# A change to a kernel

A Trainium2 kernel in raw Bass. Each change is traced through the code before it is run; then its result is given, and at the end why.

## The inputs

The reference program's inputs, by name, type and shape:

~~~text
x: float32 [64, 32, 512]
ctx_512: float32 [64, 257, 256]
L0_xattn_Wq: float32 [512, 512]
L0_xattn_Wkv: float32 [1024, 256]
L0_xattn_Wo: float32 [512, 512]
L0_attn_wq: float32 [512, 512]
L0_attn_w_down: float32 [512, 256]
L0_attn_wk_up: float32 [256, 512]
L0_attn_wv_up: float32 [256, 512]
L0_attn_wo: float32 [512, 512]
L0_ffn_Wr: float32 [512, 8]
L0_ffn_W1: float32 [8, 512, 768]
L0_ffn_W2: float32 [8, 768, 512]
L0_ffn_W3: float32 [8, 512, 768]
~~~

## The kernel

This version passes the check below. Parts that the changes do not touch are left out, as marked.

~~~python
from contextlib import ExitStack
import numpy as np
import concourse.bass as bass
from concourse import mybir
from concourse.alu_op_type import AluOpType as ALU
F32 = mybir.dt.float32
F32R = mybir.dt.float32r
I32 = mybir.dt.int32
U32 = mybir.dt.uint32
ACT = mybir.ActivationFunctionType
AX_X = mybir.AxisListType.X
P = 128
# ... lines 13 to 37 left out
def block_constants(nc, ctx, no_token, n_tok, tiles):
# ... lines 39 to 41 left out
    with nc.Block() as block:
        @block.gpsimd
        def _(pool):
# ... lines 45 to 49 left out
            for n, row in enumerate((0, 4, 8, 12)):
# ... lines 51 to 55 left out
            tiles.constants(pool)
            pool.wait_ge(s, 9)
    return ident, quad_mask
def cross_attention(nc, x_in, ctx_in, Wq, Wkv, Wo, x_res, ident, quad_mask, vlast_dram, spare,
                    spare_x, ahead, beside):
    n_tile = x_res.shape[1]
# ... lines 62 to 69 left out
    CH = 2
    LAST = CH * P
    assert NK == LAST + 1
    assert LAST_ROWS == BT * NQ
    assert n_tile % 2 == 0 and n_tile >= 6
    KW = LAST + 2
    SCALE = HD ** -0.5
    with ExitStack() as ctx:
        def sb(name, shape, dt=F32):
            return ctx.enter_context(nc.sbuf_tensor(name, shape, dt))
        def sem(name):
            return ctx.enter_context(nc.semaphore(name))
# ... lines 82 to 121 left out
        with ExitStack() as setup:
            def sbs(name, shape, dt=F32):
                return setup.enter_context(nc.sbuf_tensor(name, shape, dt))
# ... lines 125 to 149 left out
            with nc.Block() as block:
# ... lines 151 to 173 left out
                def _(pe):
                    for n, (load, blocks, _dst, width) in enumerate(jobs):
# ... lines 176 to 180 left out
                        for o, src in enumerate(blocks):
# ... lines 182 to 189 left out
                def _(act):
                    for n, (_load, blocks, (hi, _lo), width) in enumerate(jobs):
# ... lines 192 to 196 left out
                def _(dve):
# ... lines 198 to 200 left out
                    for n, (_load, blocks, (hi, lo), width) in enumerate(jobs[:n_split]):
# ... lines 202 to 214 left out
        PL = sb("PL", [LAST_ROWS, NQ, BT, HD])
        OT_hi, OT_lo = sb("OT_hi", [P, NQ, P], F32R), sb("OT_lo", [P, NQ, P], F32R)
        carrier = sb("xa_carrier", [P, 1])
# ... lines 218 to 240 left out
        with nc.Block() as block:
# ... lines 242 to 264 left out
            def _(pe):
                def turn_z(s, j, i):
                    pe.wait_ge(z_got[j], 16 * i + 16)
                    for k in range(KL):
                        for c in range(CH):
                            at = (k * CH + c) * P
                            mm = pe.transpose(bank_z[:, at:at + P], z_in[j][:, c, k * P:(k + 1) * P], ident[:])
# ... lines 272 to 540 left out
                dve.wait_ge(v_OP, n_tile)
            @block.gpsimd
            def _(pool):
                def last_key(s):
                    need(pool, pe_S, 4 * s)
                    for dst, src in ((zT_hi, zl_hi), (zT_lo, zl_lo)):
                        op = pool.tensor_copy(dst[:, :, LAST], src[:, :, bass.ds(s, 1)].rearrange("p k o -> p (k o)"))
                    op.then_inc(g_L, 1)
                def split_z(s, j, i):
                    pool.wait_ge(z_got[j], 16 * i + 16)
                    need(pool, pe_U, s)
                    pool.tensor_tensor(carrier[:], mhalf[:], mhalf[:], ALU.add)
                    pool.tensor_copy(zn_hi[:], z_in[j]).then_inc(g_Zh, 1)
                    pool.wait_ge(g_Zh, s + 1)
                    pool.tensor_tensor(zn_lo[:], z_in[j], zn_hi[:].bitcast(F32), ALU.subtract).then_inc(g_Z, 1)
                rstd_of(pool, 1)
                last_key(0)
                def tile(i, u, first, last, more):
                    for j in range(BT):
                        s = BT * i + j
                        if not (last and j == BT - 1):
                            last_key(s + 1)
                            pool.wait_ge(v_QK, s + 2)
                        split_z(s, j, i)
                        if j == 0 and more:
                            rstd_of(pool, i + 2)
                by_pair(pool, tile)
class Steps:
    def __init__(self, sem, names):
        self.sem, self.names, self.next = sem, names.split(), 0
    def done(self, op, name):
        assert self.names[self.next] == name, (name, self.names[self.next])
        self.next = (self.next + 1) % len(self.names)
        return op.then_inc(self.sem, 1)
    def wait(self, eng, i, name):
        need(eng, self.sem, len(self.names) * i + self.names.index(name) + 1)
def statistics(dve, steps, i, suffix, x, st6, mv, waiter):
    dve.memset(waiter[:], 0.0)
    steps.done(dve.bn_stats(st6[:], x), "stats" + suffix)
    steps.wait(dve, i, "stats" + suffix)
    dve.memset(waiter[:], 0.0)
    steps.done(dve.bn_aggr(mv[:], st6[:]), "aggr" + suffix)
    steps.wait(dve, i, "aggr" + suffix)
    steps.done(dve.tensor_scalar(mv[:, 1:2], mv[:, 1:2], EPS, None, ALU.add), "eps" + suffix)
def normalise(dve, steps, pool_steps, i, suffix, x, mv, rstd, out):
    pool_steps.wait(dve, i, "rstd" + suffix)
    steps.done(dve.tensor_scalar(out[:], x, mv[:, 0:1], rstd[:], ALU.subtract, ALU.mult), "xn" + suffix)
class SelfAttentionWeights:
    def __init__(self, nc, ctx, later, wq, w_down, wk_up, wv_up, wo, Wr, rope):
        def sb(name, shape):
            return ctx.enter_context(nc.sbuf_tensor(name, shape, F32))
        def rows(name, w):
            return sb(name, [P, w.shape[0] // P, w.shape[1]])
        def within(t, w):
            return t.rearrange("p (k c) -> p k c", c=w.shape[1])
        self.q, self.o = (within(slot.w13[:].rearrange("p a k c -> p (a k c)"), w) for slot, w in zip(later, (wq, wo)))
        self.k, self.v = (within(slot.w2[:].rearrange("p b c -> p (b c)"), w) for slot, w in zip(later, (wk_up, wv_up)))
        self.down = rows("sa_down", w_down)
        self.router = rows("sa_wr", Wr)
        self.rope = sb("rope_t", [P, 2, rope.shape[1] // 2])
        self.got = ctx.enter_context(nc.semaphore("sa_w_got"))
        self.loads = [(dst, src.rearrange("(k p) c -> p k c", p=P)) for dst, src in (
            (self.q, wq), (self.down[:], w_down), (self.k, wk_up), (self.v, wv_up), (self.o, wo), (self.router[:], Wr))]
        self.loads.append((self.rope[:], rope.rearrange("p (a d) -> p a d", a=2)))
    def load(self, sp):
        for dst, src in self.loads:
            sp.dma_start(dst, src).then_inc(self.got, 16)
    def wait(self, eng):
        eng.wait_ge(self.got, 16 * len(self.loads))
def self_attention_and_routing(nc, w, zeroed, first_tile, sent, late_group, x_res, ident, xs_dram, out_dram, slot_val,
                               val, idx, count, region, Tlen):
    n_tile, C = x_res.shape[1], x_res.shape[2]
    E = w.router.shape[2]
    L = w.down.shape[2]
    KC, KL, NQ, HD, BT = C // P, L // P, C // P, 32, P // Tlen
    NH = C // HD
    SCALE = HD ** -0.5
    assert HD == Tlen
    LEAD = 2
    groups = [(0, 4), (4, 4), (8, 4), (12, 2), (14, 1), (15, 1)]
# ... lines 621 to 626 stand in the diff
        def steps(name, names):
            return Steps(ctx.enter_context(nc.semaphore(name)), names)
        Wdown, Wg, rope_t = w.down, w.router, w.rope
        Wq_hi, Wq_lo = sb("sa_wq_hi", [P, KC, C], F32R), sb("sa_wq_lo", [P, KC, C], F32R)
        Wk_hi, Wk_lo = sb("sa_wk_hi", [P, KL, C], F32R), sb("sa_wk_lo", [P, KL, C], F32R)
        Wv_hi, Wv_lo = sb("sa_wv_hi", [P, KL, C], F32R), sb("sa_wv_lo", [P, KL, C], F32R)
        Wo_hi, Wo_lo = sb("sa_wo_hi", [P, KC, C], F32R), sb("sa_wo_lo", [P, KC, C], F32R)
        split_weights = [(w.q, Wq_hi, Wq_lo), (w.k, Wk_hi, Wk_lo), (w.v, Wv_hi, Wv_lo), (w.o, Wo_hi, Wo_lo)]
        below = sb("below", [P, P])
        ones = sb("ones", [P, P])
        rank8 = sb("rank8", [P, E])
        start8 = sb("start8", [P, E])
        mhalf = sb("sa_mhalf", [P, 1])
        xn, xnT = sb("sa_xn", [P, C]), sb("sa_xnT", [P, KC, P])
        xT_hi, xT_lo = sb("sa_xT_hi", [P, KC, P], F32R), sb("sa_xT_lo", [P, KC, P], F32R)
        latT_hi, latT_lo = sb("latT_hi", [P, KL, P], F32R), sb("latT_lo", [P, KL, P], F32R)
        qraw, kraw = sb("qraw", [P, C]), sb("kraw", [P, C])
        part_cos, part_sin = sb("part_cos", [P, C]), sb("part_sin", [P, C])
        qr, kr = sb("qr", [P, C]), sb("kr", [P, C])
        Qt, Kt = sb("Qt", [P, NH, Tlen]), sb("Kt", [P, NH, Tlen])
        Vt = sb("Vt", [P, LEAD, C])
        Ex, Pm, Pt = sb("Ex", [P, NH, Tlen]), sb("Pm", [P, C]), sb("Pt", [P, NH, Tlen])
        mx, sm, ri = sb("mx", [P, NH]), sb("sm", [P, NH]), sb("ri", [P, NH])
        OT_hi, OT_lo = sb("sa_OT_hi", [P, NQ, P], F32R), sb("sa_OT_lo", [P, NQ, P], F32R)
        xn2, xn2T = sb("xn2", [P, C]), sb("xn2T", [P, KC, P])
        st6, mv, rstd = sb("sa_st6", [P, 6]), sb("sa_mv", [P, 2]), sb("sa_rstd", [P, 1])
        st6b, mvb, rstdb = sb("sb_st6", [P, 6]), sb("sb_mv", [P, 2]), sb("sb_rstd", [P, 1])
        waiter, carrier = sb("sa_waiter", [P, 1]), sb("sa_carrier", [P, n_tile])
        most = max(n for _, n in groups)
        lg = [sb(f"lg{n}", [P, most, E]) for n in range(2)]
        cand = sb("cand", [P, most, E])
        top, best = sb("top", [P, 2, most]), sb("best", [P, 2, most])
        both = [sb(f"both{g}", [P, n + 1, E]) for g, (_at, n) in enumerate(groups)]
        prior = [sb(f"prior{g}", [P, n + 1, E]) for g, (_at, n) in enumerate(groups)]
        dl, ex = sb("dl", [P, most]), sb("ex", [P, 2, most])
        dest, prod = sb("dest", [P, most, E]), sb("prod", [P, most, 2, E])
        pick_all = sb("pick_all", [P, n_tile, 2 * E])
        rows = sb("rows", [P, most, 2])
        share = val[:, :, :, 1].bitcast(F32)
        b_turn, b_qo, b_lat, b_v = (ctx.enter_context(nc.psum_tensor(f"sa_bank{i}", [P, 512], F32)) for i in range(4))
        b_pv = ctx.enter_context(nc.psum_tensor("sa_pv", [P, BT, 512], F32))
        b_s = b_pv[:, 0, :]
        c_set = ctx.enter_context(nc.semaphore("sa_c_set"))
        w_hi, w_lo = ctx.enter_context(nc.semaphore("sa_w_hi")), ctx.enter_context(nc.semaphore("sa_w_lo"))
        n_early = groups[1][0] + groups[1][1]
        sent_early = ctx.enter_context(nc.semaphore("early_tokens_sent"))
        stored = ctx.enter_context(nc.semaphore("rows_stored"))
        kept = ctx.enter_context(nc.semaphore("residual_stored"))
        summed = ctx.enter_context(nc.semaphore("prior_summed"))
        pX, pQ, pL, pK, pV = (steps(n, "done") for n in ("pX", "pQ", "pL", "pK", "pV"))
        pS, pPV, pO, pX2, pG, pR = (steps(n, "done") for n in ("pS", "pPV", "pO", "pX2", "pG", "pR"))
        aX, aH, aQ, aL, aK, aV = (steps(n, "done") for n in ("aX", "aH", "aQ", "aL", "aK", "aV"))
        aE, aO, aX2, aW = (steps(n, "done") for n in ("aE", "aO", "aX2", "aW"))
        vN, vN2 = steps("vN", "stats aggr eps xn"), steps("vN2", "stats aggr eps xn")
        vH, vL, vT = steps("vH", "lo"), steps("vL", "lat"), steps("vT", "qt kt")
        vB = steps("vB", "mx sub sum rec prob pt")
        vO, vA, vG = steps("vO", "ov"), steps("vA", "add"), steps("vG", "lg")
        vR = steps("vR", "top0 eq0 cand0 best0 oh0 less top1 eq1 cand1 best1 oh1 both dl prior e1 w0 w1 dest cnt prod pos idx")
        gN, gN2 = steps("gN", "rstd"), steps("gN2", "rstd")
        gA = steps("gA", "q1 q2 qr k1 k2 kr")
        def has(i):
            return i < n_tile
        def flat(t):
            return t[:].rearrange("p k c -> p (k c)")
        def chunks(b, n=C):
            return b[:, 0:n].rearrange("p (k q) -> p k q", q=P)
        with nc.Block() as block:
            @block.sync
            def _(sp):
                n_tok = n_tile * P
                xs_t = xs_dram[0:n_tok, :].rearrange("(i p) c -> i p c", p=P)
                out_t = out_dram.rearrange("(i p) c -> i p c", p=P)
                for i in range(n_tile):
                    vA.wait(sp, i, "add")
                    sp.dma_start(out_t[i], x_res[:, i, :]).then_inc(kept, 16)
                    if i == 0:
                        sp.dma_start(xs_dram[n_tok:n_tok + 1, :], x_res[0:1, 0, :]).then_inc(kept, 16)
                    vN2.wait(sp, i, "xn")
                    sp.dma_start(xs_t[i], xn2[:]).then_inc(stored, 16)
                    if i == n_early + 2:
                        sp.wait_ge(w_hi, 4)
                        sp.wait_ge(w_lo, 4)
                        first_tile.load_weights(sp)
                    if i == n_tile - 3:
                        sp.wait_ge(stored, 16 * (i + 1))
                        sp.wait_ge(sent_early, 32 * n_early)
                        first_tile.load_places(sp)
# ... lines 714 to 716 left out
            def _(pe):
# ... lines 718 to 754 left out
                def scores(i):
# ... lines 756 to 761 left out
                    pS.done(mm, "done")
# ... lines 763 to 789 left out
                def ranks(g):
                    at, n = groups[g]
                    vR.wait(pe, g, "both")
                    last = at + n + LEAD + 1
                    if has(last):
                        aV.wait(pe, last, "done")
                    aX2.wait(pe, min(at + n, n_tile - 2) if g < len(groups) - 1 else n_tile - 1, "done")
# ... lines 797 to 848 left out
                ranks(len(groups) - 2)
                turn_again(n_tile - 1)
                gate(n_tile - 1)
                ranks(len(groups) - 1)
            @block.scalar
            def _(act):
# ... lines 855 to 886 left out
                def gate(g):
                    n = groups[g][1]
# ... lines 889 to 932 left out
                gate(len(groups) - 2)
                turned_again(n_tile - 1)
                gate(len(groups) - 1)
            @block.vector
            def _(dve):
# ... lines 938 to 963 left out
                def turn_heads(i):
                    pS.wait(dve, i - 1, "done")
# ... lines 966 to 969 left out
                def softmax_start(i):
                    s = b_s.rearrange("p (h k) -> p h k", k=Tlen)
                    pS.wait(dve, i, "done")
# ... lines 973 to 994 left out
                    vA.done(dve.tensor_tensor(x_res[:, i, :], b_qo[:], x_res[:, i, :], ALU.add), "add")
                    vA.wait(dve, i, "add")
                def logits(i):
                    g = group_of[i]
                    pG.wait(dve, i, "done")
                    vG.done(dve.tensor_copy(lg[g % 2][:, i - groups[g][0], :], b_lat[:, 0:E]), "lg")
                def choose(g):
                    at, n = groups[g]
                    picked = pick_all[:, at:at + n, :].rearrange("p t (c e) -> p t c e", c=2)
# ... lines 1004 to 1007 left out
                    vG.wait(dve, at + n - 1, "lg")
# ... lines 1009 to 1025 left out
                    for t in range(n):
                        if t:
                            dve.wait_ge(summed, sum(m - 1 for _, m in groups[:g]) + t)
# ... lines 1029 to 1032 left out
                def place(g):
                    at, n = groups[g]
                    tiles = slice(at, at + n)
                    picked = pick_all[:, tiles, :].rearrange("p t (c e) -> p t c e", c=2)
# ... lines 1037 to 1039 left out
                    vR.done(dve.reciprocal(share[:, tiles, 0], ex[:, 1, 0:n]), "w0")
                    vR.wait(dve, g, "w0")
                    vR.done(dve.tensor_tensor(share[:, tiles, 1], ex[:, 0, 0:n], share[:, tiles, 0], ALU.mult), "w1")
                    pR.wait(dve, g, "done")
                    vR.done(dve.tensor_tensor(dest[:, 0:n, :], b_v[:, 0:n * E].rearrange("p (t e) -> p t e", e=E),
                                              count[:].unsqueeze(1).to_broadcast([P, n, E]), ALU.add), "dest")
                    vR.wait(dve, g, "dest")
                    vR.done(dve.tensor_tensor(count[:], b_v[:, n * E:(n + 1) * E], count[:], ALU.add), "cnt")
# ... lines 1048 to 1052 left out
                    vR.done(dve.tensor_copy(idx[:, tiles, :], rows[:, 0:n, :]), "idx")
# ... lines 1054 to 1073 left out
                for i in range(n_tile):
# ... lines 1075 to 1086 left out
                        turn_heads(i + 1)
                    attended(i)
                    if has(i + LEAD + 1):
                        low(i + LEAD + 1)
                    if has(i + LEAD + 2):
                        normalise(i + LEAD + 2)
                    if i - 2 in ends:
                        place(ends[i - 2])
                        if ends[i - 2] == 1:
                            vR.wait(dve, 1, "idx")
                            first_tile.pick(dve)
                    if i:
                        logits(i - 1)
                    if i - 1 in ends:
                        choose(ends[i - 1])
                residual(n_tile - 1)
                statistics(vN2, n_tile - 1, st6b, mvb)
                place(len(groups) - 2)
                normalise_again(n_tile - 1)
                logits(n_tile - 1)
                choose(len(groups) - 1)
                place(len(groups) - 1)
            @block.gpsimd
            def _(pool):
                pool.memset(mhalf[:], -0.5).then_inc(c_set, 1)
                pool.memset(ones[:], 1.0).then_inc(c_set, 1)
                pool.wait_ge(c_set, 2)
                def power(steps_in, steps_out, t, mv_, rstd_):
                    steps_in.wait(pool, t, "eps")
                    steps_in.wait(pool, t - 1, "xn")
                    steps_out.done(pool.tensor_tensor(rstd_[:], mv_[:, 1:2], mhalf[:], ALU.pow), "rstd")
                def rotate(t, ready, src, out, name):
                    ready.wait(pool, t, "done")
                    if name == "k":
                        gA.wait(pool, t, "qr")
                    else:
                        gA.wait(pool, t - 1, "kr")
                    heads = "p (h d) -> p h d"
                    gA.done(pool.tensor_tensor(part_cos[:].rearrange(heads, h=NH), src[:].rearrange(heads, h=NH),
                                               rope_t[:, 0, :].unsqueeze(1).to_broadcast([P, NH, HD]), ALU.mult), name + "1")
                    pair = "p (h f e) -> p h f e"
                    for e in range(2):
                        op = pool.tensor_tensor(
                            part_sin[:].rearrange(pair, h=NH, e=2)[:, :, :, e],
                            src[:].rearrange(pair, h=NH, e=2)[:, :, :, 1 - e],
                            rope_t[:, 1, :].rearrange("p (f e) -> p f e", e=2)[:, :, e].unsqueeze(1)
                            .to_broadcast([P, NH, HD // 2]), ALU.mult)
                    gA.done(op, name + "2")
                    gA.wait(pool, t, name + "2")
                    vT.wait(pool, t - 1, name + "t")
                    gA.done(pool.tensor_tensor(out[:], part_cos[:], part_sin[:], ALU.add), name + "r")
                def send(i):
                    vR.wait(pool, group_of[i], "idx")
                    pool.tensor_tensor(carrier[:, i:i + 1], mhalf[:], mhalf[:], ALU.add)
                    for n in range(2):
                        pool.indirect_dma_start(slot_val, bass.IndirectOffsetOnAxis(ap=idx[:, i, n:n + 1], axis=0),
                                                val[:, i, n, :], None).then_inc(sent_early if i < n_early else sent, 16)
                power(vN, gN, 0, mv, rstd)
                power(vN, gN, 1, mv, rstd)
                imprecise = dict(allow_small_or_imprecise_dtypes=True)
                pool.iota(rank8[:], pattern=[[-1, E]], base=E, channel_multiplier=0, **imprecise).then_inc(c_set, 1)
                pool.iota(start8[:], pattern=[[region, E]], base=0, channel_multiplier=0, **imprecise).then_inc(c_set, 1)
                pool.iota(val[:, :, :, 0], pattern=[[P, n_tile], [0, 2]], base=0, channel_multiplier=1).then_inc(c_set, 1)
                pool.wait_ge(c_set, 5)
                pool.tensor_copy(count[:], start8[:]).then_inc(c_set, 1)
                for g, (_at, n) in enumerate(groups):
                    pool.memset(both[g][:, n, :], 0.0)
                    op = pool.memset(prior[g][:, 0, :], 0.0)
                op.then_inc(c_set, 1)
                pool.affine_select(out=below[:], in_=ones[:], compare_op=ALU.is_ge, fill=0.0, base=-1,
                                   pattern=[[1, P]], channel_multiplier=-1).then_inc(c_set, 1)
                pool.wait_ge(c_set, 8)
                w.wait(pool)
                zeroed(pool)
                power(vN, gN, 2, mv, rstd)
                rotate(0, aQ, qraw, qr, "q")
                rotate(0, aK, kraw, kr, "k")
                power(vN, gN, 3, mv, rstd)
                rotate(1, aQ, qraw, qr, "q")
                rotate(1, aK, kraw, kr, "k")
# ... lines 1167 to 1185 stand in the diff
    def __init__(self, nc, ctx, E, region, most):
        def sb(name, shape, dt=F32):
            return ctx.enter_context(nc.sbuf_tensor(name, shape, dt))
        self.E, self.region = E, region
        self.n_unit = most // P
        self.n_ask = n_ask = self.PAIRS + self.SINGLES + 1
        self.table = sb("table", [1, 2, n_ask], I32)
        self.head = [sb(f"head{n}", [1, 2], I32) for n in range(self.PICKED)]
        self.begin = sb("t_begin", [P, E])
        self.ids = sb("t_ids", [P, 2, E])
        self.level = sb("t_level", [P, self.n_unit])
        self.upto = sb("t_upto", [P, E, E])
        self.asked = sb("t_asked", [P, n_ask, 2])
        self.offset = sb("t_offset", [P, n_ask])
        self.const = ctx.enter_context(nc.semaphore("t_const"))
        self.v = ctx.enter_context(nc.semaphore("t_vector"))
        self.picked = ctx.enter_context(nc.semaphore("t_picked"))
        self.filled = ctx.enter_context(nc.semaphore("t_filled"))
        self.n_done = 0
    def constants(self, pool):
        cs, E, P_, S_ = self.const, self.E, self.PAIRS, self.SINGLES + 1
        imprecise = dict(allow_small_or_imprecise_dtypes=True)
        def iota(out, pattern, base):
            pool.iota(out, pattern=pattern, base=base, channel_multiplier=0, **imprecise).then_inc(cs, 1)
        iota(self.begin[:], [[self.region, E]], -E * self.region)
        iota(self.ids[:], [[0, 2], [1, E]], 0)
        iota(self.level[:], [[P, self.n_unit]], E * self.region)
        iota(self.asked[:, 0:P_, 0], [[1, P_]], 0)
        iota(self.asked[:, P_:, 0], [[1, S_ // 2], [0, 2]], P_)
        iota(self.asked[:, 0:P_ - 1, 1], [[0, P_ - 1]], 99)
        iota(self.asked[:, P_ - 1:P_, 1], [[0, 1]], S_ - 1)
        iota(self.asked[:, P_:, 1], [[1, S_]], 0)
        iota(self.offset[:, 0:P_], [[2 * P, P_]], 0)
        iota(self.offset[:, P_:], [[2 * P, S_ // 2], [P, 2]], 2 * P * P_)
        pool.memset(self.upto[:], 1.0).then_inc(cs, 1)
        pool.wait_ge(cs, 11)
        pool.affine_select(out=self.upto[:], in_=self.upto[:], compare_op=ALU.is_ge, fill=0.0, base=0,
                           pattern=[[1, E], [-1, E]], channel_multiplier=0).then_inc(cs, 1)
    def scratch(self, nc, ctx):
        def sb(name, shape):
            return ctx.enter_context(nc.sbuf_tensor(name, shape, F32))
        E, n_ask = self.E, self.n_ask
        self.left, self.key, self.sel = (sb(n, [P, E]) for n in ("t_left", "t_key", "t_sel"))
        self.one = [sb(f"t_one{n}", [P, 1]) for n in range(3)]
        self.cmp = sb("t_cmp", [P, E, self.n_unit])
        self.units = sb("t_units", [P, 2, E])
        self.trip = sb("t_trip", [P, 2, E, E])
        self.ends = sb("t_ends", [P, 2, 2, E])
        self.past = [sb(f"t_past{n}", [P, n_ask, 2, E]) for n in range(2)]
        self.home = sb("t_home", [P, 2, E])
        self.ask = [sb(f"t_ask{n}", [P, n_ask]) for n in range(2)]
    def chain(self, dve, op):
        self.n_done += 1
        op.then_inc(self.v, 1)
        dve.wait_ge(self.v, self.n_done)
    def pick(self, dve, count, n):
        def chain(op):
            self.chain(dve, op)
        E, key, sel, one, begin = self.E, self.key, self.sel, self.one, self.begin
        if n == 0:
            dve.wait_ge(self.const, 12)
        else:
            dve.wait_ge(self.picked, n)
        chain(dve.tensor_tensor(self.left[:], count[:], begin[:], ALU.subtract))
        chain(dve.scalar_tensor_tensor(key[:], self.left[:], float(E), self.ids[:, 0, :], ALU.mult, ALU.add))
        chain(dve.tensor_reduce(one[0][:], key[:], AX_X, ALU.max))
        chain(dve.tensor_scalar(sel[:], key[:], one[0][:], None, ALU.is_equal))
        chain(dve.tensor_tensor(key[:], sel[:], self.ids[:, 0, :], ALU.mult))
        chain(dve.tensor_reduce(one[1][:], key[:], AX_X, ALU.add))
        chain(dve.tensor_copy(self.head[n][:, 0:1], one[1][0:1, :]))
        chain(dve.tensor_tensor(key[:], sel[:], begin[:], ALU.mult))
        chain(dve.tensor_reduce(one[2][:], key[:], AX_X, ALU.add))
        chain(dve.tensor_scalar(self.head[n][:, 1:2], one[2][0:1, :], float(E * self.region), None, ALU.add))
        dve.scalar_tensor_tensor(begin[:], sel[:], 2.0 * P, begin[:], ALU.mult, ALU.add).then_inc(self.picked, 1)
    FILL_PARTS = 3
    def fill(self, dve, count, part):
        def chain(op):
            self.chain(dve, op)
        E, n_ask, units, ends, one, home = self.E, self.n_ask, self.units, self.ends, self.one, self.home
        pairs, singles, (hit, past_in), ask = units[:, 0, :], units[:, 1, :], self.past, self.ask
        def over_experts(t):
            return t[:].rearrange("p k a e -> p k (a e)")
        if part == 0:
            dve.wait_ge(self.picked, self.PICKED)
            chain(dve.tensor_tensor(self.left[:], count[:], self.begin[:], ALU.subtract))
            chain(dve.tensor_tensor(self.cmp[:], self.left[:].unsqueeze(2).to_broadcast([P, E, self.n_unit]),
                                    self.level[:].unsqueeze(1).to_broadcast([P, E, self.n_unit]), ALU.is_gt))
            chain(dve.tensor_reduce(pairs, self.cmp[:].rearrange("p e (n two) -> p e n two", two=2)[:, :, :, 1],
                                    AX_X, ALU.add))
            chain(dve.tensor_reduce(self.key[:], self.cmp[:], AX_X, ALU.add))
            chain(dve.scalar_tensor_tensor(singles, pairs, -2.0, self.key[:], ALU.mult, ALU.add))
            chain(dve.tensor_tensor(self.trip[:], units[:].unsqueeze(2).to_broadcast([P, 2, E, E]),
                                    self.upto[:].unsqueeze(1).to_broadcast([P, 2, E, E]), ALU.mult))
            chain(dve.tensor_reduce(ends[:, 0], self.trip[:], AX_X, ALU.add))
            chain(dve.tensor_tensor(ends[:, 1], ends[:, 0], units[:], ALU.subtract))
        if part == 1:
            chain(dve.tensor_reduce(one[0][:], ends[:, 0, 0, :], AX_X, ALU.max))
            chain(dve.tensor_scalar(one[1][:], one[0][:], -float(self.PAIRS), 0.0, ALU.add, ALU.max))
            chain(dve.tensor_scalar(one[2][:], one[1][:], 2.0, None, ALU.mult))
            chain(dve.tensor_scalar(ends[:, :, 1, :], ends[:, :, 1, :], one[2][:], None, ALU.add))
            for past, end in ((hit, 1), (past_in, 0)):
                chain(dve.tensor_tensor(past[:], ends[:, end].unsqueeze(1).to_broadcast([P, n_ask, 2, E]),
                                        self.asked[:].unsqueeze(3).to_broadcast([P, n_ask, 2, E]), ALU.is_le))
            chain(dve.tensor_tensor(hit[:], hit[:], past_in[:], ALU.subtract))
        if part == 2:
            chain(dve.tensor_tensor(past_in[:], hit[:], self.ids[:].unsqueeze(1).to_broadcast([P, n_ask, 2, E]), ALU.mult))
            chain(dve.tensor_reduce(ask[0][:], over_experts(past_in), AX_X, ALU.add))
            chain(dve.tensor_copy(self.table[:, 0, :], ask[0][0:1, :]))
            chain(dve.scalar_tensor_tensor(home[:, 0, :], ends[:, 1, 0, :], -2.0 * P, self.begin[:], ALU.mult, ALU.add))
            chain(dve.scalar_tensor_tensor(home[:, 1, :], pairs, 2.0 * P, self.begin[:], ALU.mult, ALU.add))
            chain(dve.tensor_tensor(past_in[:], hit[:], home[:].unsqueeze(1).to_broadcast([P, n_ask, 2, E]), ALU.mult))
            chain(dve.tensor_reduce(ask[0][:], hit[:, :, 0, :], AX_X, ALU.add))
            chain(dve.tensor_tensor(ask[0][:], ask[0][:], self.offset[:], ALU.mult))
            chain(dve.tensor_reduce(ask[1][:], over_experts(past_in), AX_X, ALU.add))
            dve.scalar_tensor_tensor(self.table[:, 1, :], ask[1][0:1, :], float(E * self.region), ask[0][0:1, :],
                                     ALU.add, ALU.add).then_inc(self.filled, 1)
class WeightSlot:
    def __init__(self, nc, ctx, c, C, pair):
        self.c, self.pair = c, pair
        self.w13 = ctx.enter_context(nc.sbuf_tensor(f"raw13_{c}", [P, 2, C // P, pair * P], F32))
        self.w2 = ctx.enter_context(nc.sbuf_tensor(f"raw2_{c}", [P, pair, C], F32))
        self.got = ctx.enter_context(nc.semaphore(f"raw_got{c}"))
    def load(self, sp, W1, W3, W2, e):
        cols = slice(self.c * self.pair * P, (self.c + 1) * self.pair * P)
        for a, src in enumerate((W1, W3)):
            sp.dma_start(self.w13[:, a], src[bass.ds(e, 1), :, cols].rearrange("e (k p) h -> p (e k) h", p=P)
                         ).then_inc(self.got, 16)
        sp.dma_start(self.w2[:], W2[bass.ds(e, 1), cols, :].rearrange("e (b p) w -> p (e b) w", p=P)).then_inc(self.got, 16)
class FirstTile:
    def __init__(self, nc, ctx, tiles, slots, weights, slot_val, xs_dram, xg, count):
        self.tiles, self.slots, self.weights, self.slot_val, self.xs_dram = tiles, slots, weights, slot_val, xs_dram
        self.xg, self.count = xg, count
        self.of_row = ctx.enter_context(nc.sbuf_tensor("of_row0", [P, 2, 2], U32))
        self.carrier = ctx.enter_context(nc.sbuf_tensor("first_carrier", [P, 2], F32))
        self.of_got = ctx.enter_context(nc.semaphore("first_of_got"))
        self.x_got = ctx.enter_context(nc.semaphore("first_x_got"))
    def pick(self, dve):
        self.tiles.pick(dve, self.count, 0)
    def load_weights(self, sp):
        W1, W3, W2 = self.weights
        sp.wait_ge(self.tiles.picked, 1)
        e = sp.value_load(self.tiles.head[0][0:1, 0:1], min_val=0, max_val=W1.shape[0] - 1)
        for slot in self.slots:
            slot.load(sp, W1, W3, W2, e)
    def load_places(self, sp):
        row = sp.value_load(self.tiles.head[0][0:1, 1:2], min_val=0, max_val=self.slot_val.shape[0] - 2 * P)
        sp.dma_start(self.of_row[:].rearrange("p c o -> p (c o)"),
                     self.slot_val[bass.ds(row, 2 * P), :].rearrange("(p c) o -> p (c o)", c=2)).then_inc(self.of_got, 16)
    def gather(self, pool, n_token):
        pool.wait_ge(self.of_got, 16)
        for c in range(2):
            pool.tensor_tensor(self.carrier[:, c:c + 1], self.count[:, 0:1], self.count[:, 0:1], ALU.add)
            pool.indirect_dma_start(self.xg[:, c, :], None, self.xs_dram[0:n_token, :],
                                    bass.IndirectOffsetOnAxis(ap=self.of_row[:, c, 0:1], axis=0)
                                    ).then_inc(self.x_got, 16)
def experts(nc, W1, W3, W2, xs_dram, slot_val, out_dram, tiles, slots, first_tile, val, idx, late_group, sent, ident):
    n_tile = val.shape[1]
    n_tok = n_tile * P
    E, C, H = W1.shape
    KC, NH = C // P, H // P
    PAIR = 2
    NS = NH // PAIR
    W = PAIR * P
    ROWS = 2 * P
    n_slot = slot_val.shape[0]
    count = first_tile.count
    table = tiles.table
    N_TRIP = tiles.SINGLES
    N_WORK = 3 * N_TRIP + 2
    assert tiles.PICKED == 2 and tiles.PAIRS == 2 * N_TRIP and N_TRIP >= 3
    SINGLE = 2
    CH = (2, 2, 1)
    def index(t, pos):
        return 3 * t + pos
    def chunks(t, pos):
        return 5 * t + 2 * pos + CH[pos]
    def before(t, pos):
        return (t, pos - 1) if pos else (t - 1, SINGLE)
    def following(t, pos):
        return (t, pos + 1) if pos < SINGLE else (t + 1, 0)
    with ExitStack() as ctx:
        def sb(name, shape, dt=F32):
            return ctx.enter_context(nc.sbuf_tensor(name, shape, dt))
        def steps(name, names):
            return Steps(ctx.enter_context(nc.semaphore(name)), names)
        def steps3(name, of_pair, of_single):
            names = [f"{pos}{n}" for pos, part in enumerate((of_pair, of_pair, of_single)) for n in part.split()]
            return Steps(ctx.enter_context(nc.semaphore(name)), " ".join(names))
        hi13, lo13 = sb("hi13", [P, NS, 2, KC, W], F32R), sb("lo13", [P, NS, 2, KC, W], F32R)
        hi2, lo2 = sb("hi2", [P, NS, PAIR, C], F32R), sb("lo2", [P, NS, PAIR, C], F32R)
        of_row = [first_tile.of_row] + [sb(f"of_row{pos}", [P, CH[pos], 2], U32) for pos in (1, SINGLE)]
        xg = [first_tile.xg] + [sb(f"xg{pos}", [P, CH[pos], C]) for pos in (1, SINGLE)]
        acc = sb("acc", [P, 2, C])
        xT_hi, xT_lo = sb("xT_hi", [P, KC, ROWS], F32R), sb("xT_lo", [P, KC, ROWS], F32R)
        sl, af = sb("sl", [P, 2, ROWS]), sb("af", [P, 2, ROWS])
        a_hi, a_lo = sb("a_hi", [P, 2, ROWS], F32R), sb("a_lo", [P, 2, ROWS], F32R)
        carrier = sb("e_carrier", [P, 1])
        bank = [ctx.enter_context(nc.psum_tensor(f"mo_bank{i}", [P, 512], F32)) for i in range(8)]
        bank_hg, bank_y, bank_x, bank_a = bank[0:2], bank[2:4], bank[4:6], bank[6:8]
        x_got = ctx.enter_context(nc.semaphore("x_got"))
        of_got = ctx.enter_context(nc.semaphore("of_got"))
        acc_got = ctx.enter_context(nc.semaphore("acc_got"))
        acc_put = ctx.enter_context(nc.semaphore("acc_put"))
        vY = ctx.enter_context(nc.semaphore("vY"))
        carried = ctx.enter_context(nc.semaphore("e_carried"))
        pM = steps3("pM", "HG0 HG1 Y0 HG2 Y1 HG3 Y2 HG4 Y3 HG5 Y4 Y5", "HG0 HG1 T0 HG2 T1 Y0 T2 Y1 Y2")
        pX = steps("pX", "XT")
        aM = steps3("aM", "s0 s1 s2 s3 s4 s5", "s0 s1 t0 s2 t1 t2")
        vM = steps3("vM", " ".join(f"m{j} h{j} a{j}" for j in range(NH)), "m0 m1 t0 m2 t1 t2")
        aX, vX = steps3("aX", "x0 x1", "x0"), steps3("vX", "x0 x1", "x0")
        pieces = [(c, q) for c in range(NS) for q in range(3)]
        aW, vW = (steps(n, " ".join(f"p{c}{q}" for c, q in pieces)) for n in ("aW", "vW"))
        when = ({0: [(0, 1, 0), (0, 1, 1)], 1: [(0, 1, 2), (0, 2, 0)], 2: [(0, 2, 1), (0, 2, 2)],
                 3: [(1, 0, 0), (1, 0, 1)], 4: [(1, 0, 2), (1, 1, 0)], 5: [(1, 1, 1)], 6: [(1, 1, 2)]},
                {0: [(0, 2, 0)], 1: [(0, 2, 1), (0, 2, 2)], 2: [(1, 0, 0), (1, 0, 1)], 3: [(1, 0, 2)],
                 4: [(1, 1, 0), (1, 1, 1)], 6: [(1, 1, 2)]},
                {0: [(0, 2, 0), (0, 2, 1)], 1: [(0, 2, 2)], 2: [(1, 0, 0)], 3: [(1, 0, 1)], 4: [(1, 0, 2)]})
        def part(c, q):
            if q == 2:
                return [t.rearrange("p b w -> p (b w)") for t in (slots[c].w2[:], hi2[:, c], lo2[:, c])]
            return [t.rearrange("p k w -> p (k w)") for t in (slots[c].w13[:, q], hi13[:, c, q], lo13[:, c, q])]
        def pieces_at(t, pos, place, last):
            return [(at, c, q) for ahead, c, q in when[pos].get(place, []) if not (ahead and last)
                    for at in [following(t, pos) if ahead else (t, pos)]]
        def last_of(kind, pos, buffer):
            if pos == SINGLE:
                return f"{pos}{kind}{2 if buffer == 0 else 1}"
            return f"{pos}{kind}{NH - 2 + buffer}"
        def by_tile(eng, tile):
            def triple(t, first, last):
                for pos in range(3):
                    tile(t, pos, first and pos == 0, False)
            peeled(eng, N_TRIP, triple)
            tile(N_TRIP, 0, False, False)
            tile(N_TRIP, 1, False, True)
        with nc.Block() as block:
            @block.sync
            def _(sp):
                def slot_of(t, pos):
                    return bass.ds(tiles.PAIRS + t if pos == SINGLE else 2 * t + pos - tiles.PICKED, 1)
# ... lines 1426 to 1440 left out
                sp.wait_ge(tiles.picked, 2)
                second_e = sp.value_load(tiles.head[1][0:1, 0:1], min_val=0, max_val=E - 1)
                second_row = sp.value_load(tiles.head[1][0:1, 1:2], min_val=0, max_val=n_slot - ROWS)
                sp.wait_ge(sent, 32 * (n_tile - 8))
                places(0, 1, second_row, None)
                def tile(t, pos, first, last):
                    if first:
                        weights(0, 1, second_e)
                        sp.wait_ge(tiles.filled, 1)
# ... lines 1450 to 1459 left out
            def _(pe):
                def turn(t, pos, first=False):
                    if first:
                        pe.wait_ge(first_tile.x_got, 32)
# ... lines 1464 to 1558 left out
            def slot_free(eng, t, pos, c, q):
                tb, pb = before(t, pos)
                at = c if pb == SINGLE else PAIR * c + PAIR - 1
                pM.wait(eng, tb, f"{pb}{'Y' if q == 2 else 'HG'}{at}")
# ... lines 1563 to 1630 left out
            def _(dve):
# ... lines 1632 to 1663 left out
                tiles.pick(dve, count, 1)
                def tile(t, pos, first, last):
# ... lines 1666 to 1683 left out
                    for j in range(NH):
# ... lines 1685 to 1697 left out
                        if first and 1 <= j <= tiles.FILL_PARTS:
                            tiles.fill(dve, count, j - 1)
# ... lines 1700 to 1703 left out
            def _(pool):
                n_carried = 0
                def carry():
                    nonlocal n_carried
                    need(pool, carried, n_carried)
                    pool.tensor_tensor(carrier[:], count[:, 0:1], count[:, 0:1], ALU.add).then_inc(carried, 1)
                    n_carried += 1
                def send(i):
                    for n in range(2):
                        pool.indirect_dma_start(slot_val, bass.IndirectOffsetOnAxis(ap=idx[:, i, n:n + 1], axis=0),
                                                val[:, i, n, :], None).then_inc(sent, 16)
# ... lines 1715 to 1738 left out
                for i in range(late_group, n_tile):
                    send(i)
# ... lines 1741 to 1751 left out
def perceiver_block(nc, x, ctx_512, xWq, xWkv, xWo, wq, w_down, wk_up, wv_up, wo, Wr, W1, W2, W3, rope, out):
    B, T, C = x.shape
    E = Wr.shape[1]
    n_tok = B * T
    n_tile = n_tok // P
    late_group = n_tile - 2
    region = n_tok + 2 * P
    n_slot = E * region + 2 * P
    xs = nc.dram_tensor("xs", (n_tok + 1, C), F32).ap()
    slot_val = nc.dram_tensor("slot_val", (n_slot, 2), U32).ap()
    v_last = nc.dram_tensor("v_last_rows", (B, C), F32).ap()
    out = out.rearrange("b t c -> (b t) c")
    with ExitStack() as ctx:
        def sb(name, shape, dt=F32):
            return ctx.enter_context(nc.sbuf_tensor(name, shape, dt))
        count = sb("count", [P, E])
# ... lines 1768 to 1773 left out
        tiles = TileTable(nc, ctx, E, region, n_tok)
        first_tile = FirstTile(nc, ctx, tiles, slots, (W1, W3, W2), slot_val, xs, xg, count)
        sent = ctx.enter_context(nc.semaphore("tokens_sent"))
        assert n_slot % P == 0
# ... lines 1778 to 1780 left out
        ident, quad_mask = block_constants(nc, ctx, no_token, n_tok, tiles)
        tiles.scratch(nc, ctx)
        with ExitStack() as attention:
# ... lines 1784 to 1787 left out
            self_attention_and_routing(nc, weights, lambda eng: eng.wait_ge(x_zero, 16), first_tile, sent, late_group,
                                       x_res, ident, xs, out, slot_val, val, idx, count, region, T)
        experts(nc, W1, W3, W2, xs, slot_val, out, tiles, slots, first_tile, val, idx, late_group, sent, ident)
# ... lines 1791 to 1809 left out
~~~

## The check

Each version is built for the chip and then run in the instruction-level simulator with its race detector on. The run must end, and the outputs must be finite and agree with the reference within bounds. A version can fail by a data race, a semaphore race, a deadlock, NaN or inf, wrong values, a read of memory that it has not written, or a refusal by the build. The simulator fills memory that was never written with NaN and refuses most reads of bytes that still belong to an earlier tile.

## Change 1, to the kernel above

~~~diff
--- before.py
+++ after.py
@@ -621,6 +621,8 @@
     assert sum(n for _, n in groups) == n_tile and groups[-2][0] == late_group
     group_of = {i: g for g, (at, n) in enumerate(groups) for i in range(at, at + n)}
     ends = {at + n - 1: g for g, (at, n) in enumerate(groups)}
+    sends = {i + 6: [i] for i in range(8)} | {n_tile - 2: [8, 9], n_tile - 1: [10, 11]}
+    assert n_tile == 16 and groups[2] == (8, 4)
     with ExitStack() as ctx:
         def sb(name, shape, dt=F32):
             return ctx.enter_context(nc.sbuf_tensor(name, shape, dt))
@@ -1167,19 +1169,21 @@
                 for i in range(n_tile):
                     if i:
                         power(vN2, gN2, i - 1, mvb, rstdb)
+                    if i in sends:
+                        pS.wait(pool, i, "done")
+                        if i == n_tile - 1:
+                            first_tile.gather(pool, n_early * P)
+                        for j in sends[i]:
+                            send(j)
                     if has(i + LEAD):
                         rotate(i + LEAD, aQ, qraw, qr, "q")
                     if has(i + LEAD + 2):
                         power(vN, gN, i + LEAD + 2, mv, rstd)
                     if has(i + LEAD):
                         rotate(i + LEAD, aK, kraw, kr, "k")
-                    for g, (at, n) in enumerate(groups):
-                        for j in range(n):
-                            if i == min(at + n + 2 + j, n_tile - 1) and at + n + 1 < n_tile:
-                                send(at + j)
-                    if i == n_tile - 2:
-                        first_tile.gather(pool, n_early * P)
                 power(vN2, gN2, n_tile - 1, mvb, rstdb)
+                for j in range(n_tile - 4, late_group):
+                    send(j)
                 pool.wait_ge(sent_early, 32 * n_early)
 class TileTable:
     PICKED, PAIRS, SINGLES = 2, 14, 7
~~~

### Trace

**Step 1. The diff by hunk.**
- Hunk 1 adds a dict `sends`, `{i + 6: [i] for i in range(8)}` plus entries for `n_tile - 2` and `n_tile - 1`, and an assert on `n_tile == 16` and `groups[2] == (8, 4)`. It touches tile numbers only.
- Hunk 2a adds, after `power(vN2, gN2, i - 1, mvb, rstdb)`, a Pool wait on `pS`, then the sends. At `i == n_tile - 1`, `first_tile.gather` comes before them. Among others it touches `pS`, `vR`, `of_got`, `carrier`, `idx`, `val`, `slot_val`, `count`, `first_tile.carrier`, `xg`.
- Hunk 2b removes the old send loop and the gather at the end of trip `n_tile - 2`.
- Hunk 2c adds sends of `range(n_tile - 4, late_group)` after the last `power`.

**Step 2. Is every tile still sent once, on the right semaphore?** Old trips: tiles 0..3 at 6..9, tiles 4..7 at 10..13, tile 8 at 14, tiles 9..13 at 15. New: 0..7 at 6..13, 8 and 9 at 14, 10 and 11 at 15, and `range(12, 14)` after the loop. Tiles 14 and 15 go out in `for i in range(late_group, n_tile)`. `sent_early` gets 8 × 32 = 256, which meets `32 * n_early`. `sent` gets 8 × 32 = 256, which meets `32 * (n_tile - 8)`. The counts agree. The assert holds for `groups = [(0, 4), (4, 4), (8, 4), (12, 2), (14, 1), (15, 1)]`.

**Step 3. Can the earlier sends deadlock Pool?** `send(0)` at trip 6 now stands before `rotate(8)` and `power(vN, gN, 10, ...)`. It waits for `vR` "idx" of group 0. With `ends = {3: 0, 7: 1, 11: 2, 13: 3, 14: 4, 15: 5}`, `place(0)` runs in DVE trip 5, `place(1)` in 9, `place(2)` in 13, `place(3)` in 15. `normalise(10)` is in DVE trip 6 and `turn_heads(8)` in trip 7, both behind `place(0)` in DVE order, so `place(0)` does not consume what Pool trip 6 now holds back. Trip 10, the first of group 1, has the same distance: `place(1)` in DVE trip 9. At trip 14, `place(2)` was in DVE trip 13. No cycle through these waits.

**Step 4. Can the new `pS` wait deadlock?** At trip i Pool waits for scores(i) before rotating tile i+2. On DVE, `turn_heads(i + 1)` begins with `pS.wait(dve, i - 1, "done")` for its own argument, hence scores(i), and in program order it precedes `normalise(i + 4)`. So scores(i) cannot need `power` of tile i+4. Heads of tile i+2 are turned in DVE trip i+1, later again. The PE body is left out, so its whole order is unseen, but nothing printed closes a cycle. Only PE raises `pS`, and the wait is a threshold on a rising count, so no other increment can meet it falsely.

**Step 5. The gather's inputs at trip 15.** `pool.wait_ge(self.of_got, 16)` needs `load_places`, issued by SP in its trip 13 after `stored` reaches 224 and `sent_early` reaches 256. Tiles 0..7 were issued by Pool trip 13, so this is reachable. SP trip 13 also needs xn2 of tile 13, whose rstd is the `power` at the start of Pool trip 14. That is reached. `of_row` is therefore written before the indirect load, and the rows of `xs` below 1024 have landed.

**Step 6. Do sends 8 and 9 disturb `load_places`?** Both are unordered against it, but tile 8 already was, because the old trip 14 sent it without any wait on `of_got`. Each send scatters to the positions in its own `idx`, and tile 9 belongs to the same group. No new kind of overlap appears. Carrier columns are one per tile, so those writes do not repeat.

**Step 7. Who else touches what the gather reads?** The gather runs `pool.tensor_tensor(self.carrier[:, c:c + 1], self.count[:, 0:1], self.count[:, 0:1], ALU.add)` for c = 0 and 1. `count` is not constant. Every `place(g)` rewrites it whole: `dve.tensor_tensor(count[:], b_v[:, n * E:(n + 1) * E], count[:], ALU.add), "cnt"`. Column 0 is included. `place(2)` (DVE trip 13) lies behind the gather's read, since Pool passed "idx" of group 2 for tile 8 at trip 14. The next writer is `place(3)`, in DVE trip 15. Is the read ordered before that write?

**Step 8. The order in the old code.** The old gather ended Pool trip 14. Next on Pool was `power(vN2, gN2, 14, ...)`, raising `gN2` for tile 14. `place(3)` waits `pR.wait(dve, g, "done")`; `ranks(3)` on PE waits `aX2` of tile `min(14, 14)` = 14; that needs xn2 of tile 14, which needs `gN2` of tile 14. The `gN2` increment followed the gather on Pool, so the chain carried the read of `count` ahead of "cnt".

**Step 9. The order in the new code.** In trip 15 `power(vN2, gN2, 14, ...)` now stands ahead of the gather. Once `gN2` for tile 14 is raised, DVE can obtain xn2(14), PE `ranks(3)`, and DVE `place(3)`, all without Pool passing `pS`, `of_got` or the `count` reads. Which later Pool signals could hold DVE back? In trip 15, `has(17)` and `has(19)` are false, so no `gA` or `gN` increment exists. The sends raise `sent`, the gather raises `x_got`, and no printed wait of `place(3)` concerns either. The next is `gN2` of tile 15, which DVE needs for `normalise_again(15)`, printed after both `place(3)` and `place(len(groups) - 2)`. So "cnt" of groups 3 and 4 has no path from the gather.

**Step 10. Does the reverse order exist?** The gather might be forced after "cnt" of group 3 instead. Its waits are `pS` of tile 15, raised by PE before DVE's softmax of tile 15, and `of_got`, which hangs on SP trip 13. Neither follows `place(3)`. The waits for group 3's "idx" come only in `send(12)` and `send(13)`, after the loop. The Trainium skill's overview page says engines run independently and are ordered only by semaphores, and that unsynced access to one memory is a real hazard. The read and the write of `count[:, 0:1]` are unordered both ways.

**Step 11. The remaining places.** `send(10)` and `send(11)` wait group 2's "idx"; `send(12)` and `send(13)` wait group 3's. The last `power` needs "eps" of tile 15, which DVE reaches without Pool's later work. These close.

**Step 12. Weighing.** Deadlock is unlikely on the printed lines, and the counts agree. The fault is the gather's move past `power` of tile 14: Pool reads SBUF `count` while DVE `place(3)` may write it, on every input. The values in `first_tile.carrier` appear to be filler, so outputs could stay right; the race detector should be what objects. The forecast is a data race on `count`.

Verdict before the run: it fails with a data race (chance of passing: 6 in 100).

### Result

The version failed with a data race.

~~~text
RaceCondition: Single-core race (core 0)
WRITE(count) without proper synchronization with prior op READ(count) which is Pool instruction #577, but this WRITE is only synchronized with Pool instructions through #574.
Prior Instruction I-10134 :  PL TensorTensor out=[dt.float32@first_carrier_set+1:[[2, 128], [1, 1]]] in=[dt.float32@count_set:[[8, 128], [1, 1]], dt.float32@count_set:[[8, 128], [1, 1]]] op=AluOpType.add 
Current Instruction I-9562 : DVE TensorTensor wait:S[vR]>=84 out=[dt.float32@count_set:[[8, 128], [1, 8]]] in=[dt.float32@sa_bank3_set+16:[[512, 128], [1, 8]], dt.float32@count_set:[[8, 128], [1, 8]]] op=AluOpType.add  update:S[vR]++1
~~~

## Trying a fix

Step 9 found it: vR>=84 is 22 × 3 + 18, "dest" of group 3, so I-9562 is `place(3)`'s "cnt", synchronized through Pool #574, while the gather's read of `count` is #577. One repair is a never-rewritten filler source; `tiles.offset` supplies it and keeps the gather's place.

~~~diff
--- before.py
+++ after.py
@@ -1339,5 +1339,5 @@
         pool.wait_ge(self.of_got, 16)
         for c in range(2):
-            pool.tensor_tensor(self.carrier[:, c:c + 1], self.count[:, 0:1], self.count[:, 0:1], ALU.add)
+            pool.tensor_tensor(self.carrier[:, c:c + 1], self.tiles.offset[:, 0:1], self.tiles.offset[:, 0:1], ALU.add)
             pool.indirect_dma_start(self.xg[:, c, :], None, self.xs_dram[0:n_token, :],
                                     bass.IndirectOffsetOnAxis(ap=self.of_row[:, c, 0:1], axis=0)
~~~

Both gather additions now read `offset`, which Pool fills in `constants` and waits for with `pool.wait_ge(cs, 11)`; the only other printed access is a read in `fill`. Groups 3, 4 and 5 may then write `count` freely. Shape and dtype match, and no space, semaphore count or order changes. The remaining risk is a second race hidden by the first, likely around the moved sends or left-out lines; the trace's counts and waits speak against it. Chance of passing: 86 in 100.

The patched version passed the check.

The run confirms that replacing the filler operand is enough; the patched version was not run on a chip. It cures the fault: the gather no longer reads `count`, and no order is added. The gather and the sends stay where the change put them, so nothing is given up. A never-rewritten source is not the only repair: the passing kernel keeps `count` as the filler and has the gather ahead of `power` of tile 14. `carry` in `experts` also reads `count`, but no printed line there writes it; part of that block is left out, and the passing run shows no race there.

## Why change 1 failed

The rule comes from the message: a write must be ordered after an earlier read of the same bytes, even where the value read is filler. In the passing kernel the tile 14 `gN2` increment followed the gather and protected the read, by a chain that rests partly on left-out lines.

On a chip the read could return an old or new count, but no printed line reads `first_tile.carrier`, and the read leaves `count` intact; likely only the checker objects (not run).

The trace in hindsight. The forecast was right, by the real cause. Steps 7 to 9 decided it, and they hold.

Recounted: 8 × 32 = 256 on both semaphores, `stored` 224 at SP trip 13, `place(3)` in DVE trip 15, `has(17)` and `has(19)` false.

Steps 4, 8 and 10 rest partly on left-out PE, ACT and DVE lines. The message confirms step 9 for group 3; group 4's write is not named by it. The patched version keeps the same sends and waits, so the doubts about deadlock and about sends 8 and 9 in steps 3 to 6 close for the simulator. No second fault showed.

To carry over. When a block moves from before to after an instruction that raises a semaphore, list every operand the block reads or writes, filler operands included, and check whether a later conflicting access by another engine or a DMA was ordered only through that increment.
